# A change to a kernel

A Trainium2 kernel in raw Bass. Each change is traced through the code before it is run; then its result is given, and at the end why.

## The inputs

From the reference program:

~~~python
kernel_name = 'mk_gnn_resnorm_d2_gnn_r8_6b898e'
~~~

The reference program's inputs, by name, type and shape:

~~~text
x: float32 [6250, 128]
src: int32 [100000]
dst: int32 [100000]
edge_attr_32: float32 [100000, 32]
L0_gnn_W1: float32 [128, 16]
L0_gnn_b1: float32 [16]
L0_gnn_R1: float32 [128, 16]
L0_gnn_W2: float32 [16, 128]
L0_gnn_b2: float32 [128]
L0_gnn_R2: float32 [16, 128]
L1_gnn_W1: float32 [160, 256]
L1_gnn_b1: float32 [256]
L1_gnn_g1: float32 [256]
L1_gnn_be1: float32 [256]
L1_gnn_W2: float32 [256, 128]
L1_gnn_b2: float32 [128]
L1_gnn_Wu: float32 [256, 128]
L1_gnn_bu: float32 [128]
L1_gnn_gu: float32 [128]
L1_gnn_beu: float32 [128]
~~~

## The kernel

This version passes the check below. Parts that the changes do not touch are left out, as marked.

~~~python
import concourse.bass as bass
from concourse import mybir
from contextlib import ExitStack
P = 128
G = 8
GE = G * P
WIN = 128
CH = 7
CN = CH * P
W = 14
B = 9
PARTS = 3
def gnn(nc, x, src, dst, ea, A, out):
    f32, bf16, i32 = mybir.dt.float32, mybir.dt.bfloat16, mybir.dt.int32
    ALU, ACT, AX = mybir.AluOpType, mybir.ActivationFunctionType, mybir.AxisListType
    N, C = x.shape
    E, EC = ea.shape
    H0 = A["L0_W1"].shape[1]
    H1 = A["L1_W1"].shape[1]
    HH = H1 // P
# ... lines 21 to 23 left out
    NT = -(-N // P)
    NCH = NT // CH
    NP = NT * P
    TAIL = N - (NT - 1) * P
    TW = 64
    ONE = PARTS * H0
    QW = H1 + EC
    RW = QW + 1
    SUMW = NP + WIN
    EPS = 1e-5
    INVALID = 1.0e6
    TC = ONE + 1
# ... lines 36 to 54 left out
    tab3 = nc.dram_tensor("tab_x1", (NP, RW), f32, kind="Internal").ap()
    ctx = ExitStack()
    with ctx:
        def sb(name, shape, dt=f32):
            return ctx.enter_context(nc.sbuf_tensor(name, shape, dt))
        def sem(name):
            return ctx.enter_context(nc.semaphore(name))
        sums = sb("sums", [P, HH, SUMW])
        x1s = sb("x1s", [P, NT, C])
        ux = sb("ux", [P, NT, C])
        xr = sb("xr", [P, NT, H0])
        hs = sb("hs", [P, NT, H0])
        deg = sb("deg", [P, NT])
        invdeg = sb("invdeg", [P, NT])
# ... lines 69 to 81 left out
        ident = sb("ident", [P, P])
        iota = sb("iota", [P, WIN], bf16)
        S = sb("S", [TC, H0 + 1])
        WR1 = sb("WR1", [C, 2 * H0])
        WR2 = sb("WR2", [2 * H0 + 1, C])
        b1b = sb("b1b", [P, H0])
        WA = sb("WA", [C, QW + C])
        WAc = sb("WAc", [C, H1])
        WQ = sb("WQ", [P, QW])
        rowA = sb("rowA", [P, QW])
        b1c = sb("b1c", [P, H1])
        be1b = sb("be1b", [P, H1])
        bub, gub, beub = sb("bub", [P, C]), sb("gub", [P, C]), sb("beub", [P, C])
        W2Wu = sb("W2Wu", [P, HH, C])
        b2Wu = sb("b2Wu", [P, C])
        epsb = sb("epsb", [P, 1])
        idx = [sb(f"idx{u}", [P, G], i32) for u in range(2)]
        zbanks = [ctx.enter_context(nc.psum_tensor(f"banks{2 * b}", [P, 1024], f32)) for b in range(3)]
        banks = [zbanks[b // 2][:, b % 2 * 512:(b % 2 + 1) * 512] for b in range(6)]
        banks += [ctx.enter_context(nc.psum_tensor(f"bank{b}", [P, 512], f32)) for b in (6, 7)]
        with ExitStack() as tmp:
            def ts_(name, shape, dt=f32):
                return tmp.enter_context(nc.sbuf_tensor(name, shape, dt))
# ... lines 105 to 124 left out
            s_v = sem("s_v")
# ... lines 126 to 171 left out
                    def link(ins):
                        n[0] += 1
                        ins.then_inc(s_v, 1)
                        v.wait_ge(s_v, n[0])
# ... lines 176 to 258 left out
        def need(eng, s, value):
            if not isinstance(value, int) or value > 0:
                eng.wait_ge(s, value)
        def each(eng, n, first=1):
            def run(body):
                for i in range(first):
                    body(i)
                with eng.Fori(first, n) as i:
                    body(i)
            return run
# ... lines 269 to 274 left out
        def chain(eng, s, start):
            n = [0]
            def link(ins):
                n[0] += 1
                ins.then_inc(s, 1)
                eng.wait_ge(s, start + n[0])
            return link, n
        SPLIT = 2 * PARTS - 2
        def split(link, tab, source, r):
            for k in range(PARTS - 1):
                part = tab[:, :, k * H0:(k + 1) * H0]
                link(nc.vector.tensor_copy(part, source))
                link(nc.vector.tensor_tensor(out=r[:], in0=source, in1=part, op=ALU.subtract))
                source = r[:]
            return nc.vector.tensor_copy(tab[:, :, (PARTS - 1) * H0:PARTS * H0], source)
        with ExitStack() as tmp:
            def ts2(name, shape, dt=f32):
                return tmp.enter_context(nc.sbuf_tensor("c_" + name, shape, dt))
# ... lines 293 to 308 left out
            s_col, s_pool, s_v = sem("c_col"), sem("c_pool"), sem("c_v")
            s_mm, s_rows_, s_rowsb, s_st, s_T = (sem("c_" + a) for a in "mm rows rowsb st T".split())
# ... lines 311 to 313 left out
                def _(sp):
                    for to, of in ((dcol, dst), (scol, src)):
                        sp.dma_start(to[:, 0:NBLK - 1, :], of[EA:EA + (NBLK - 1) * BR * P].rearrange(
                            "(k r e) -> r k e", k=NBLK - 1, e=P)).then_inc(s_col, 16)
                        first = EA + (NBLK - 1) * BR * P
                        sp.dma_start(to[0:LASTC, NBLK - 1, :],
                                     of[first:first + LASTC * P].rearrange("(r e) -> r e", e=P)).then_inc(s_col, 16)
                        sp.dma_start(to[LASTC:BR, NBLK - 1, :],
                                     of[E - P:E][None, :].broadcast_to((BR - LASTC, P))).then_inc(s_col, 16)
# ... lines 323 to 325 left out
                    def link(ins):
                        n[0] += 1
                        ins.then_inc(s_pool, 1)
                        pool.wait_ge(s_pool, n[0])
# ... lines 330 to 416 left out
        rows_of = lambda tab, i: tab[bass.ds(i * CN, CN), :].rearrange("(t p) c -> p t c", p=P)
        tiles = lambda bank, k, w: banks[bank][:, 0:k * w].rearrange("p (k c) -> p k c", c=w)
        def load_nodes(sp, to, i, s_loaded):
            sp.dma_start(to[:], rows_of(x, i)).then_inc(s_loaded, 16)
# ... lines 421 to 426 left out
        with ExitStack() as tmp:
            xc = tmp.enter_context(nc.sbuf_tensor("n1_xc", [P, CH, C], f32))
            xT = tmp.enter_context(nc.sbuf_tensor("n1_xT", [P, CH, P], f32))
            tab = tmp.enter_context(nc.sbuf_tensor("n1_tab", [P, CH, TW], bf16))
            r = tmp.enter_context(nc.sbuf_tensor("n1_r", [P, CH, H0], f32))
            s_x, s_xt, s_xT, s_xTsb, s_p = sem("n1_x"), sem("n1_xt"), sem("n1_xT"), sem("n1_xTsb"), sem("n1_p")
            s_v, s_tab, s_st, s_kept = sem("n1_v"), sem("n1_tab"), sem("n1_st"), sem("n1_kept")
            with nc.Block() as block:
                @block.sync
                def _(sp):
                    def store(i):
                        sp.wait_ge(s_tab, i + 1)
                        sp.dma_start(rows_of(tab1, i), tab[:]).then_inc(s_st, 16)
                    @each(sp, NCH - 1)
                    def _(i):
                        need(sp, s_xT, i)
                        load_nodes(sp, xc, i, s_x)
                        store(i)
# ... lines 445 to 449 left out
                def _(pe):
                    @each(pe, NCH)
                    def _(i):
                        pe.wait_ge(s_x, 16 * i + 16)
# ... lines 454 to 464 left out
                def _(act):
                    @each(act, NCH)
                    def _(i):
                        act.wait_ge(s_xT, i + 1)
                        need(act, s_p, i)
                        nc.scalar.copy(xT[:, 0:4, :], tiles(0, 4, P))
                        nc.scalar.copy(xT[:, 4:CH, :], tiles(1, CH - 4, P)).then_inc(s_xTsb, 1)
                        act.wait_ge(s_tab, i + 1)
                        nc.scalar.copy(table[:, bass.ds(i * CH, CH), :], tab[:]).then_inc(s_kept, 1)
                @block.vector
                def _(v):
                    nc.vector.memset(tab[:], 0.0).then_inc(s_v, 1)
                    v.wait_ge(s_v, 1)
                    nc.vector.memset(tab[:, :, ONE:ONE + 1], 1.0)
                    @each(v, NCH)
                    def _(i):
# ... lines 481 to 487 left out
                        split(link, tab, ps[:, :, 0:H0], r).then_inc(s_tab, 1)
        s_idx = [sem(f"a_idx{u}") for u in range(2)]
        s_rows = [sem(f"a_rows{u}") for u in range(2)]
        s_hot = sem("a_hot")
        s_sum = [sem(f"a_sum{u}") for u in range(2)]
        s_add = [sem(f"a_add{u}") for u in range(2)]
        s_ea = [sem(f"a_ea{u}") for u in range(2)]
        s_eaT, s_eaTsb, s_q, s_s = sem("a_eaT"), sem("a_eaTsb"), sem("a_q"), sem("a_s")
        s_var = [sem(f"a_var{u}") for u in range(2)]
        s_std, s_norm, s_act, s_c, s_rec = sem("a_std"), sem("a_norm"), sem("a_act"), sem("a_c"), sem("a_rec")
# ... lines 498 to 502 left out
                def _(v):
                    for h in halves:
                        nc.vector.memset(sums[0:parts, h, :], 0.0)
                    nc.vector.tensor_copy(rel[:], rel0[:])
                    nc.vector.tensor_copy(base[:], base0[:])
# ... lines 508 to 510 left out
                def _(pool):
                    pool.dma_reset(range(s_rows[0].num, s_rows[1].num + 1))
                    for s in s_rows:
                        pool.sem_clear(s)
                @block.vector
                def _(v):
                    for s in of_pass:
                        v.sem_clear(s)
                    nc.vector.tensor_scalar(rel[:], rel[:], float(WIN), None, ALU.subtract)
                    nc.vector.tensor_scalar(base[:], base[:], WIN, N, ALU.add, ALU.min)
# ... lines 521 to 523 left out
        def gather(table, rows, u, w, idx, s_rows):
            nc.gpsimd.nop(nofuse=True)
            for j in range(G):
                nc.gpsimd.indirect_dma_start(
                    out=rows[u][:, j, :], out_offset=None, in_=table[:, :],
                    in_offset=bass.IndirectOffsetOnAxis(ap=idx[u][:, j:j + 1], axis=0)).then_inc(s_rows[u], 16)
# ... lines 530 to 534 left out
        def sum_pass0(table, half, rows, hot):
            with nc.Block() as block:
                @block.sync
                def _(sp):
                    @each(sp, NG // 2 - 1)
                    def _(i):
                        for u in range(2):
                            load_indices(sp, i, u, False)
                    load_indices(sp, NG // 2 - 1, 0, False)
                    load_indices(sp, NG // 2 - 1, 1, True)
                @block.gpsimd
                def _(pool):
                    @each(pool, NG // 2)
                    def _(i):
                        for u in range(2):
                            pool.wait_ge(s_idx[u], 16 * i + 16)
                            need(pool, s_sum[u], i)
                            gather(table, rows, u, TW, idx, s_rows)
                @block.vector
                def _(v):
                    @each(v, NG // 2)
                    def _(i):
# ... lines 557 to 559 left out
                        for u in range(2):
                            at = v.value_load(base[0:1, bass.ds(2 * i + u, 1)], min_val=0, max_val=N)
# ... lines 562 to 564 left out
                            nc.vector.tensor_tensor(out=to, in0=to, in1=banks[u][0:TW, 0:WIN],
                                                    op=ALU.add).then_inc(s_add[u], 1)
# ... lines 567 to 584 left out
        f_oh, f_z, f_act, f_app, f_out, f_place, f_add = (
            sem("f_" + a) for a in "oh z act app out place add".split())
        f_idx = [sem(f"f_idx{u}") for u in range(4)]
        f_rows = [sem(f"f_rows{u}") for u in range(4)]
        f_hot, f_sum, f_gadd = sem("f_hot"), sem("f_sum"), sem("f_gadd")
# ... lines 590 to 594 left out
        def fast_pass(tab_dram, half, rows, idxs, hot, lo_hot, comp_hot, counts, sumsb, place, zb):
# ... lines 596 to 601 left out
            with nc.Block() as block:
                @block.sync
                def _(sp):
                    def load(g, u, k):
                        need(sp, f_rows[u], 16 * G * k)
                        sp.dma_start(idxs[u][:], src_of(g * GE)).then_inc(f_idx[u], 16)
                    @each(sp, IT)
                    def _(i):
                        for u in range(4):
                            load(4 * i + u, u, i)
                    load(4 * IT, 0, IT)
                @block.gpsimd
                def _(pool):
                    def group(g, u, k):
                        pool.wait_ge(f_idx[u], 16 * k + 16)
                        need(pool, f_sum, g - 3)
                        gather(tab_dram, rows, u, TW, idxs, f_rows)
                    @each(pool, IT)
                    def _(i):
                        for u in range(4):
                            group(4 * i + u, u, i)
                    group(4 * IT, 0, IT)
# ... lines 624 to 696 left out
                def keep_sums(v, t, s):
# ... lines 698 to 701 left out
                    nc.vector.tensor_copy(sumsb[s][:], OUT[0:B * W, 0:TC]).then_inc(f_out, 1)
                def add(v, start, batches, groups, done):
# ... lines 704 to 706 left out
                    nc.vector.tensor_tensor(out=to, in0=to, in1=NODE[0:TC, 0:WIN], op=ALU.add).then_inc(done, 1)
# ... lines 708 to 754 left out
                def _(pool):
                    pool.dma_reset(range(f_rows[0].num, f_rows[3].num + 1))
                    for s in f_rows:
                        pool.sem_clear(s)
                @block.vector
                def _(v):
                    for s in of_fast:
                        v.sem_clear(s)
        def hidden_stage():
            with ExitStack() as tmp:
                sc = tmp.enter_context(nc.sbuf_tensor("n2_sc", [TC, CN], f32))
                tab = tmp.enter_context(nc.sbuf_tensor("n2_tab", [P, CH, TW], bf16))
# ... lines 767 to 769 left out
                s_sc, s_m, s_v, s_tab, s_st, s_kept = (sem("n2_" + a) for a in "sc m v tab st kept".split())
                with nc.Block() as block:
                    @block.sync
                    def _(sp):
                        @each(sp, NCH)
                        def _(i):
                            sp.wait_ge(s_tab, i + 1)
                            sp.dma_start(rows_of(tab2, i), tab[:]).then_inc(s_st, 16)
                        sp.wait_ge(s_st, 16 * NCH)
                    @block.scalar
                    def _(act):
                        @each(act, NCH)
                        def _(i):
                            need(act, s_m, i)
                            nc.scalar.copy(sc[:], sums[0:TC, 0, bass.ds(i * CN, CN)]).then_inc(s_sc, 1)
                            act.wait_ge(s_tab, i + 1)
                            nc.scalar.copy(table[:, bass.ds(i * CH, CH), :], tab[:]).then_inc(s_kept, 1)
                    @block.tensor
                    def _(pe):
                        @each(pe, NCH)
                        def _(i):
                            pe.wait_ge(s_sc, i + 1)
                            need(pe, s_tab, i)
                            for k in range(CH):
                                last = nc.tensor.matmul(banks[2][:, k * 32:k * 32 + H0 + 1], sc[:, k * P:(k + 1) * P],
                                                        S[:], start=True, stop=True)
                            last.then_inc(s_m, 1)
                    @block.vector
                    def _(v):
                        nc.vector.memset(tab[:], 0.0).then_inc(s_v, 1)
                        v.wait_ge(s_v, 1)
                        nc.vector.memset(tab[:, :, ONE:ONE + 1], 1.0)
                        steps = 6 + SPLIT
                        @each(v, NCH)
                        def _(i):
                            v.wait_ge(s_m, i + 1)
                            ps = tiles(2, CH, 32)
                            at = bass.ds(i * CH, CH)
                            link, n = chain(v, s_v, 1 + i * steps)
                            nc.vector.tensor_copy(deg[:, at], ps[:, :, H0])
                            link(nc.vector.tensor_scalar(inv[:], ps[:, :, H0], 1.0, None, ALU.max))
                            link(nc.vector.reciprocal(inv[:], inv[:]))
                            nc.vector.tensor_copy(invdeg[:, at], inv[:])
                            link(nc.vector.tensor_tensor(out=h[:], in0=ps[:, :, 0:H0],
                                                         in1=inv[:, :].unsqueeze(2).broadcast_to((P, CH, H0)),
                                                         op=ALU.mult))
                            link(nc.vector.tensor_tensor(out=h[:], in0=h[:], in1=xr[:, at, :], op=ALU.add))
                            link(nc.vector.tensor_scalar(h[:], h[:], 0.0, None, ALU.max))
                            link(nc.vector.tensor_copy(hs[:, at, :], h[:]))
                            need(v, s_st, 16 * i)
                            need(v, s_kept, i)
                            split(link, tab, h[:], r).then_inc(s_tab, 1)
                            assert n[0] == steps
        def x1_stage():
# ... lines 824 to 943 stand in the diff
            link(last)
            nc.vector.nop(nofuse=True)
            for k in range(CH):
                last = nc.vector.bn_aggr(ag[:, k, :], st[:, k, :])
            last.then_inc(s_done, 1)
        def normalize(to, u, ag, rstd):
            for k in range(CH):
                last = nc.vector.tensor_scalar(to[:, k, :], u[:, k, :], ag[:, k, 0:1], rstd[:, k:k + 1],
                                               ALU.subtract, ALU.mult)
            return last
        def sum_pass1(rows, ebuf, eaT, s, hid, hot, prod, var, std, rstd):
            QB, TB, AB = range(4), 4, (5, 6)
            with nc.Block() as block:
                @block.sync
                def _(sp):
                    def load(i, u, last):
                        load_indices(sp, i, u, last)
                        need(sp, s_var[u], i)
                        sp.dma_start(ebuf[u][:], ea_of(LAST if last else (2 * i + u) * GE)).then_inc(s_ea[u], 16)
                    @each(sp, NG // 2 - 1)
                    def _(i):
                        for u in range(2):
                            load(i, u, False)
                    load(NG // 2 - 1, 0, False)
                    load(NG // 2 - 1, 1, True)
                @block.gpsimd
                def _(pool):
                    @each(pool, NG // 2)
                    def _(i):
                        for u in range(2):
                            pool.wait_ge(s_idx[u], 16 * i + 16)
                            need(pool, s_var[u], i)
                            gather(tab3, rows, u, RW, idx, s_rows)
# ... lines 977 to 1010 left out
                    def _(k):
                        for u in range(2):
                            products(pe, k, u)
                            turn_edges(pe, k + u, 1 - u)
                            sum_group(pe, k - 1, u)
# ... lines 1016 to 1028 left out
                def deviation(act, k, u):
                    act.wait_ge(s_var[u], k + 1)
                    nc.scalar.activation(std[u][:], var[u][:], ACT.Sqrt, bias=epsb[:], scale=1.0 / H1
                                         ).then_inc(s_std, 1)
                def gelu(act, k, u):
                    g = 2 * k + u
                    for b in range(2):
                        act.wait_ge(s_norm, 2 * g + b + 1)
                        part = hid[u][:, b * G // 2:(b + 1) * G // 2, :]
                        nc.scalar.activation(part, part, ACT.Gelu).then_inc(s_act, 1)
                @block.scalar
                def _(act):
                    keep_turned(act, 0, 0)
                    deviation(act, 0, 0)
                    keep_turned(act, 0, 1)
                    deviation(act, 0, 1)
                    keep_turned(act, 1, 0)
                    gelu(act, 0, 0)
                    with act.Fori(1, NG // 2 - 1) as k:
                        for u in range(2):
                            deviation(act, k, u)
                            keep_turned(act, k + u, 1 - u)
                            gelu(act, k - 1 + u, 1 - u)
                    k = NG // 2 - 1
                    deviation(act, k, 0)
                    keep_turned(act, k, 1)
                    gelu(act, k - 1, 1)
                    deviation(act, k, 1)
                    gelu(act, k, 0)
                    gelu(act, k, 1)
                def add_rows(v, k, u):
                    g = 2 * k + u
                    need(v, s_norm, 2 * g - 2)
                    v.wait_ge(s_rows[u], 16 * G * k + 16 * G)
                    for j in range(G):
                        v.wait_ge(s_q, G * g + j + 1)
                        nc.vector.tensor_tensor(out=s[u][:, j, :], in0=rows[u][:, j, 0:QW],
                                                in1=banks[QB[j % len(QB)]][:, 0:QW], op=ALU.add).then_inc(s_s, 1)
                    v.wait_ge(s_s, G * g + G)
                    v.wait_ge(s_ea[u], 16 * k + 16)
                    link, _ = chain(v, s_c, 3 * g)
                    link(nc.vector.tensor_tensor(out=prod[:], in0=s[u][:, :, H1:QW],
                                                 in1=ebuf[u][:, :].rearrange("p (j c) -> p j c", c=EC), op=ALU.mult))
                    link(nc.vector.tensor_reduce(var[u][:], prod[:], AX.X, ALU.add))
                    link(nc.vector.tensor_tensor(out=var[u][:], in0=var[u][:], in1=rows[u][:, :, QW], op=ALU.add))
                    nc.vector.tensor_scalar(var[u][:], var[u][:], 0.0, None, ALU.max).then_inc(s_var[u], 1)
                def scale_rows(v, k, u):
                    g = 2 * k + u
                    v.wait_ge(s_std, g + 1)
                    need(v, s_norm, 2 * g)
                    nc.vector.reciprocal(rstd[:], std[u][:]).then_inc(s_rec, 1)
                    v.wait_ge(s_rec, g + 1)
                    for j in range(G):
                        last = nc.vector.scalar_tensor_tensor(out=hid[u][:, j, :], in0=s[u][:, j, 0:H1],
                                                              scalar=rstd[:, j:j + 1], in1=be1b[:], op0=ALU.mult,
                                                              op1=ALU.add)
                        if j % 4 == 3:
                            last.then_inc(s_norm, 1)
                    one_hot(hot, g, u)
                def add_sums(v, k, u):
                    g = 2 * k + u
                    at = v.value_load(base[0:1, bass.ds(g, 1)], min_val=0, max_val=N)
                    v.wait_ge(s_sum[u], k + 1)
                    need(v, s_add[1 - u], k + u)
                    to = sums[:, :, bass.ds(at, WIN)]
                    nc.vector.tensor_tensor(out=to, in0=to, in1=banks[AB[u]][:, 0:HH * WIN].rearrange(
                        "p (h n) -> p h n", h=HH), op=ALU.add).then_inc(s_add[u], 1)
                @block.vector
                def _(v):
                    add_rows(v, 0, 0)
                    add_rows(v, 0, 1)
                    scale_rows(v, 0, 0)
                    @from_one(v, NG // 2)
                    def _(k):
                        for u in range(2):
                            add_rows(v, k, u)
                            scale_rows(v, k - 1 + u, 1 - u)
                            add_sums(v, k - 1, u)
# ... lines 1107 to 1110 left out
        def update_stage():
            with ExitStack() as tmp:
                def t(name, shape, dt=f32):
                    return tmp.enter_context(nc.sbuf_tensor("n4_" + name, shape, dt))
                sc = t("sc", [P, HH, CN])
                u1, w, y = t("u", [P, CH, C]), t("w", [P, CH, C]), t("y", [P, CH, C])
                st, ag, std = t("st", [P, CH, 6]), t("ag", [P, CH, 2]), t("std", [P, CH])
                s_sc, s_m, s_v, s_var, s_std, s_g, s_gd, s_y, s_st, s_stt = (
                    sem("n4_" + a) for a in "sc m v var std g gd y st stt".split())
                with nc.Block() as block:
                    @block.sync
                    def _(sp):
                        @each(sp, NCH - 1)
                        def _(i):
                            sp.wait_ge(s_y, i + 1)
                            sp.dma_start(rows_of(out, i), y[:]).then_inc(s_st, 16)
                        sp.wait_ge(s_y, NCH)
                        first = (NCH - 1) * CN
                        sp.dma_start(out[first:first + (CH - 1) * P, :].rearrange("(t p) c -> p t c", p=P),
                                     y[:, 0:CH - 1, :]).then_inc(s_st, 16)
                        sp.dma_start(out[N - TAIL:N, :], y[0:TAIL, CH - 1, :]).then_inc(s_stt, 16)
                        sp.wait_ge(s_st, 16 * NCH)
                        sp.wait_ge(s_stt, 16)
                    @block.scalar
                    def _(act):
                        @each(act, NCH)
                        def _(i):
                            need(act, s_m, i)
                            nc.scalar.copy(sc[:], sums[:, :, bass.ds(i * CN, CN)]).then_inc(s_sc, 1)
                            for n in range(2):
                                act.wait_ge(s_var, 2 * i + n + 1)
                                nc.scalar.activation(std[:], ag[:, :, 1], ACT.Sqrt, bias=epsb[:]).then_inc(s_std, 1)
# ... lines 1143 to 1146 left out
                    def _(pe):
                        @each(pe, NCH)
                        def _(i):
                            pe.wait_ge(s_sc, i + 1)
# ... lines 1151 to 1156 left out
                            last.then_inc(s_m, 1)
                    @block.vector
                    def _(v):
                        steps = 9
                        @each(v, NCH)
                        def _(i):
                            link, n = chain(v, s_v, i * steps)
                            v.wait_ge(s_m, i + 1)
# ... lines 1165 to 1169 left out
                            v.wait_ge(s_std, 2 * i + 1)
# ... lines 1171 to 1174 left out
                            nc.vector.tensor_tensor(out=w[:], in0=w[:], in1=beub[:, :].unsqueeze(1).broadcast_to(
                                (P, CH, C)), op=ALU.add).then_inc(s_g, 1)
# ... lines 1177 to 1180 left out
                            v.wait_ge(s_std, 2 * i + 2)
                            link(nc.vector.reciprocal(std[:], std[:]))
                            need(v, s_st, 16 * i)
                            normalize(y, u1, ag, std).then_inc(s_y, 1)
                            assert n[0] == steps, n
        with ExitStack() as tmp:
            def some(n, name, shape, dt=f32):
                return [tmp.enter_context(nc.sbuf_tensor(f"{name}{u}", shape, dt)) for u in range(n)]
            rows, idxs = some(4, "rows0_", [P, G, TW], bf16), some(4, "idx0_", [P, G], i32)
# ... lines 1190 to 1203 left out
                def _(v):
                    for s in range(2):
                        nc.vector.memset(counts[s][:, :, B * W:P], 0.0)
# ... lines 1207 to 1211 left out
        with ExitStack() as tmp:
            def two(name, shape, dt=f32):
                return [tmp.enter_context(nc.sbuf_tensor(f"{name}{u}", shape, dt)) for u in range(2)]
            rows, ebuf, eaT = two("rows1_", [P, G, RW]), two("ebuf", [P, G * EC]), two("eaT", [P, 2, P])
            s, hid, hot = two("s", [P, G, QW]), two("hid", [P, G, H1]), two("hot1_", [P, G, WIN])
            var, std = two("var", [P, G]), two("std", [P, G])
            prod = tmp.enter_context(nc.sbuf_tensor("prod", [P, G, EC], f32))
            rstd = tmp.enter_context(nc.sbuf_tensor("rstd", [P, G], f32))
# ... lines 1220 to 1240 left out
~~~

## The check

Each version is built for the chip and then run in the instruction-level simulator with its race detector on. The run must end, and the outputs must be finite and agree with the reference within bounds. A version can fail by a data race, a semaphore race, a deadlock, NaN or inf, wrong values, a read of memory that it has not written, or a refusal by the build. The simulator fills memory that was never written with NaN and refuses most reads of bytes that still belong to an earlier tile.

## Change 1, to the kernel above

~~~diff
--- before.py
+++ after.py
@@ -824,120 +824,211 @@
             with ExitStack() as tmp:
                 def t(name, shape, dt=f32):
                     return tmp.enter_context(nc.sbuf_tensor("n3_" + name, shape, dt))
+                BW = QW + C + H1
+                CUT = 4
                 sc, xc, z = t("sc", [TC, CN]), t("xc", [P, CH, C]), t("z", [P, CH, 2 * H0])
                 zT = t("zT", [2 * H0 + 1, CH, P])
                 u1, st, ag = t("u", [P, CH, C]), t("st", [P, CH, 6]), t("ag", [P, CH, 2])
                 std, x1c, x1T = t("std", [P, CH]), t("x1c", [P, CH, C]), t("x1T", [P, CH, P])
-                tab, pc, junk = t("tab", [P, CH, RW]), t("pc", [P, H1]), t("junk", [P, H1])
-                uxc, degc, sq = t("uxc", [P, C]), t("degc", [P, CH]), t("sq", [P, 1])
+                tab, junk, degc = t("tab", [P, CH, RW]), t("junk", [P, H1]), t("degc", [P, CH])
+                rest, part = t("rest", [1, BW]), t("part", [1, PARTS, BW], bf16)
+                bias = t("bias", [PARTS, BW], bf16)
+                ones3 = t("ones3", [PARTS, P], bf16)
                 s_sc, s_x, s_xt, s_m, s_z, s_zT, s_zTsb = (sem("n3_" + a) for a in "sc x xt m z zT zTsb".split())
-                s_u, s_v, s_var, s_std, s_x1, s_x1T, s_x1Tsb = (
-                    sem("n3_" + a) for a in "u v var std x1 x1T x1Tsb".split())
-                s_wa, s_ev, s_st = (sem("n3_" + a) for a in "wa ev st".split())
+                s_u, s_ud, s_v, s_var, s_std, s_x1, s_x1T, s_x1Tsb = (
+                    sem("n3_" + a) for a in "u ud v var std x1 x1T x1Tsb".split())
+                s_part, s_bias, s_wa, s_tab, s_ux, s_kept, s_split, s_st = (
+                    sem("n3_" + a) for a in "part bias wa tab ux kept split st".split())
                 with nc.Block() as block:
                     @block.sync
                     def _(sp):
                         def store(i):
-                            sp.wait_ge(s_ev, CH * (i + 1))
-                            sp.dma_start(rows_of(tab3, i), tab[:]).then_inc(s_st, 16)
-                        @each(sp, NCH - 1)
+                            sp.wait_ge(s_tab, CH * i + CUT)
+                            rows = rows_of(tab3, i)
+                            sp.dma_start(rows[:, 0:CUT, :], tab[:, 0:CUT, :]).then_inc(s_st, 16)
+                            sp.wait_ge(s_tab, CH * i + CH)
+                            sp.dma_start(rows[:, CUT:CH, :], tab[:, CUT:CH, :]).then_inc(s_st, 16)
+                        load_nodes(sp, xc, 0, s_x)
+                        sp.wait_ge(s_part, 1)
+                        for k in range(PARTS):
+                            sp.dma_start(bias[k:k + 1, :], part[:, k, :]).then_inc(s_bias, 16)
+                        @each(sp, NCH - 2)
                         def _(i):
-                            need(sp, s_x1, i)
-                            load_nodes(sp, xc, i, s_x)
+                            sp.wait_ge(s_ud, i + 1)
+                            load_nodes(sp, xc, i + 1, s_x)
                             store(i)
-                        sp.wait_ge(s_x1, NCH - 1)
+                        sp.wait_ge(s_ud, NCH - 1)
                         load_last_nodes(sp, xc, s_xt, s_x)
+                        store(NCH - 2)
                         store(NCH - 1)
-                        sp.wait_ge(s_st, 16 * NCH)
+                        sp.wait_ge(s_st, 32 * NCH)
+                    def copy_sums(act, i):
+                        need(act, s_m, i)
+                        nc.scalar.copy(sc[:], sums[0:TC, 1, bass.ds(i * CN, CN)]).then_inc(s_sc, 1)
+                    def copy_zT(act, i):
+                        act.wait_ge(s_zT, i + 1)
+                        nc.scalar.copy(zT[0:2 * H0, 0:4, :], tiles(0, 4, P)[0:2 * H0])
+                        nc.scalar.copy(zT[0:2 * H0, 4:CH, :], tiles(1, CH - 4, P)[0:2 * H0]).then_inc(s_zTsb, 1)
+                    def deviation(act, i):
+                        act.wait_ge(s_var, i + 1)
+                        nc.scalar.activation(std[:], ag[:, :, 1], ACT.Sqrt, bias=epsb[:]).then_inc(s_std, 1)
+                    def keep_table(act, i, some):
+                        for k in some:
+                            act.wait_ge(s_wa, i * CH + k + 1)
+                            nc.scalar.copy(tab[:, k, 0:QW], banks[4 + 2 * (k % 2)][:, 0:QW])
+                            nc.scalar.activation(junk[:], banks[5 + 2 * (k % 2)][:, 0:H1], ACT.Square,
+                                                 accum_out=tab[:, k, QW:RW]).then_inc(s_tab, 1)
+                    def act_step(act, i, front):
+                        if front:
+                            copy_sums(act, i + 1)
+                        act.wait_ge(s_x1T, i + 1)
+                        need(act, s_wa, CH * i)
+                        nc.scalar.copy(x1T[:, 0:4, :], tiles(0, 4, P))
+                        nc.scalar.copy(x1T[:, 4:CH, :], tiles(1, CH - 4, P)).then_inc(s_x1Tsb, 1)
+                        need(act, s_st, 32 * i)
+                        keep_table(act, i, range(0, 2))
+                        if front:
+                            copy_zT(act, i + 1)
+                        keep_table(act, i, range(2, 6))
+                        if front:
+                            deviation(act, i + 1)
+                        keep_table(act, i, range(6, CH))
                     @block.scalar
                     def _(act):
-                        @each(act, NCH)
+                        copy_sums(act, 0)
+                        copy_zT(act, 0)
+                        deviation(act, 0)
+                        @each(act, NCH - 1)
                         def _(i):
-                            need(act, s_m, i)
-                            nc.scalar.copy(sc[:], sums[0:TC, 1, bass.ds(i * CN, CN)]).then_inc(s_sc, 1)
-                            act.wait_ge(s_zT, i + 1)
-                            nc.scalar.copy(zT[0:2 * H0, 0:4, :], tiles(0, 4, P)[0:2 * H0])
-                            nc.scalar.copy(zT[0:2 * H0, 4:CH, :], tiles(1, CH - 4, P)[0:2 * H0]).then_inc(s_zTsb, 1)
-                            act.wait_ge(s_var, i + 1)
-                            nc.scalar.activation(std[:], ag[:, :, 1], ACT.Sqrt, bias=epsb[:]).then_inc(s_std, 1)
-                            act.wait_ge(s_x1T, i + 1)
-                            nc.scalar.copy(x1T[:, 0:4, :], tiles(0, 4, P))
-                            nc.scalar.copy(x1T[:, 4:CH, :], tiles(1, CH - 4, P)).then_inc(s_x1Tsb, 1)
+                            act_step(act, i, True)
+                        act_step(act, NCH - 1, False)
+                    def sum_parts(pe, i):
+                        pe.wait_ge(s_sc, i + 1)
+                        need(pe, s_ud, i)
+                        for k in range(CH):
+                            last = nc.tensor.matmul(banks[2][:, k * H0:(k + 1) * H0], sc[:, k * P:(k + 1) * P],
+                                                    S[:, 0:H0], start=True, stop=True)
+                        last.then_inc(s_m, 1)
+                    def turn_z(pe, i):
+                        pe.wait_ge(s_z, i + 1)
+                        for k in range(CH):
+                            last = nc.tensor.transpose(banks[k // 4][0:2 * H0, k % 4 * P:(k % 4 + 1) * P],
+                                                       z[:, k, :], ident[:])
+                        last.then_inc(s_zT, 1)
+                    def z_products(pe, i):
+                        pe.wait_ge(s_zTsb, i + 1)
+                        for k in range(CH):
+                            last = nc.tensor.matmul(banks[2 + k // 4][:, k % 4 * C:(k % 4 + 1) * C], zT[:, k, :],
+                                                    WR2[:], start=True, stop=True)
+                        last.then_inc(s_u, 1)
+                    def table_products(pe, i, some):
+                        for k in some:
+                            if k != 1:
+                                need(pe, s_tab, i * CH + max(k - 1, 0))
+                                need(pe, s_ux, i * CH + max(k - 1, 0))
+                            by_gamma, plain = banks[4 + 2 * (k % 2)], banks[5 + 2 * (k % 2)]
+                            nc.tensor.matmul(by_gamma[:, 0:QW + C], ones3[:], bias[:, 0:QW + C], start=True, stop=False)
+                            nc.tensor.matmul(by_gamma[:, 0:QW + C], x1T[:, k, :], WA[:], start=False, stop=True)
+                            nc.tensor.matmul(plain[:, 0:H1], ones3[:], bias[:, QW + C:BW], start=True, stop=False)
+                            nc.tensor.matmul(plain[:, 0:H1], x1T[:, k, :], WAc[:], start=False,
+                                             stop=True).then_inc(s_wa, 1)
+                    def pe_step(pe, i, front):
+                        if front:
+                            sum_parts(pe, i + 1)
+                        pe.wait_ge(s_x1, i + 1)
+                        for k in range(CH):
+                            last = nc.tensor.transpose(banks[k // 4][:, k % 4 * P:(k % 4 + 1) * P], x1c[:, k, :],
+                                                       ident[:])
+                        last.then_inc(s_x1T, 1)
+                        pe.wait_ge(s_x1Tsb, i + 1)
+                        table_products(pe, i, range(0, 2))
+                        if front:
+                            turn_z(pe, i + 1)
+                        table_products(pe, i, range(2, 4))
+                        if front:
+                            z_products(pe, i + 1)
+                        table_products(pe, i, range(4, CH))
                     @block.tensor
                     def _(pe):
-                        @each(pe, NCH)
+                        sum_parts(pe, 0)
+                        turn_z(pe, 0)
+                        z_products(pe, 0)
+                        pe.wait_ge(s_bias, 16 * PARTS)
+                        @each(pe, NCH - 1)
                         def _(i):
-                            pe.wait_ge(s_sc, i + 1)
-                            need(pe, s_ev, CH * i)
-                            for k in range(CH):
-                                last = nc.tensor.matmul(banks[2][:, k * H0:(k + 1) * H0], sc[:, k * P:(k + 1) * P],
-                                                        S[:, 0:H0], start=True, stop=True)
-                            last.then_inc(s_m, 1)
-                            pe.wait_ge(s_z, i + 1)
-                            for k in range(CH):
-                                last = nc.tensor.transpose(banks[k // 4][0:2 * H0, k % 4 * P:(k % 4 + 1) * P],
-                                                           z[:, k, :], ident[:])
-                            last.then_inc(s_zT, 1)
-                            pe.wait_ge(s_zTsb, i + 1)
-                            for k in range(CH):
-                                last = nc.tensor.matmul(banks[3 + k // 4][:, k % 4 * C:(k % 4 + 1) * C], zT[:, k, :],
-                                                        WR2[:], start=True, stop=True)
-                            last.then_inc(s_u, 1)
-                            pe.wait_ge(s_x1, i + 1)
-                            for k in range(CH):
-                                last = nc.tensor.transpose(banks[k // 4][:, k % 4 * P:(k % 4 + 1) * P], x1c[:, k, :],
-                                                           ident[:])
-                            last.then_inc(s_x1T, 1)
-                            pe.wait_ge(s_x1Tsb, i + 1)
-                            for k in range(CH):
-                                if k >= 2:
-                                    pe.wait_ge(s_ev, i * CH + k - 1)
-                                nc.tensor.matmul(banks[5 + k % 2][:, 0:QW + C], x1T[:, k, :], WA[:], start=True,
-                                                 stop=True)
-                                b = (7, 2)[k % 2]
-                                nc.tensor.matmul(banks[b][:, 0:H1], x1T[:, k, :], WAc[:], start=True,
-                                                 stop=True).then_inc(s_wa, 1)
+                            pe_step(pe, i, True)
+                        pe_step(pe, NCH - 1, False)
+                    @block.gpsimd
+                    def _(pool):
+                        @each(pool, NCH)
+                        def _(i):
+                            pool.wait_ge(s_x1, i + 1)
+                            nc.gpsimd.tensor_copy(x1s[:, bass.ds(i * CH, CH), :], x1c[:]).then_inc(s_kept, 1)
+                    def make_z(v, i):
+                        at = bass.ds(i * CH, CH)
+                        v.wait_ge(s_m, i + 1)
+                        nc.vector.tensor_copy(z[:, :, H0:2 * H0], hs[:, at, :])
+                        nc.vector.tensor_tensor(out=z[:, :, 0:H0], in0=tiles(2, CH, H0),
+                                                in1=invdeg[:, at].unsqueeze(2).broadcast_to((P, CH, H0)),
+                                                op=ALU.mult).then_inc(s_z, 1)
+                    LINKS = 3
+                    def variance(v, i):
+                        link, n = chain(v, s_v, LINKS * i)
+                        v.wait_ge(s_u, i + 1)
+                        v.wait_ge(s_x, 16 * i + 16)
+                        nc.vector.tensor_tensor(out=u1[:, 0:4, :], in0=tiles(2, 4, C), in1=xc[:, 0:4, :], op=ALU.add)
+                        nc.vector.tensor_tensor(out=u1[:, 4:CH, :], in0=tiles(3, CH - 4, C),
+                                                in1=xc[:, 4:CH, :], op=ALU.add).then_inc(s_ud, 1)
+                        v.wait_ge(s_ud, i + 1)
+                        moments(link, u1, st, ag, s_var)
+                        return link, n
+                    def make_x1(v, i, link, n):
+                        v.wait_ge(s_std, i + 1)
+                        link(nc.vector.reciprocal(std[:], std[:]))
+                        need(v, s_kept, i)
+                        v.wait_ge(s_var, i + 1)
+                        link(normalize(x1c, u1, ag, std))
+                        nc.vector.tensor_copy(degc[:], deg[:, bass.ds(i * CH, CH)]).then_inc(s_x1, 1)
+                        assert n[0] == LINKS
+                    def keep_ux(v, i, some):
+                        for k in some:
+                            v.wait_ge(s_wa, i * CH + k + 1)
+                            nc.vector.scalar_tensor_tensor(
+                                out=ux[:, bass.ds(i * CH + k, 1), :], in0=b2Wu[:, :].unsqueeze(1),
+                                scalar=degc[:, k:k + 1],
+                                in1=banks[4 + 2 * (k % 2)][:, QW:QW + C].unsqueeze(1), op0=ALU.mult,
+                                op1=ALU.add).then_inc(s_ux, 1)
+                    def dve_step(v, i, front):
+                        if front:
+                            make_z(v, i + 1)
+                        keep_ux(v, i, range(0, 4))
+                        if front:
+                            state = variance(v, i + 1)
+                        keep_ux(v, i, range(4, CH))
+                        if front:
+                            v.wait_ge(s_ux, (i + 1) * CH)
+                            make_x1(v, i + 1, *state)
                     @block.vector
                     def _(v):
                         nc.vector.memset(zT[2 * H0:2 * H0 + 1, :, :], 1.0)
-                        steps = 3 + 3 * CH
-                        @each(v, NCH)
+                        nc.vector.memset(ones3[:], 1.0)
+                        nc.vector.tensor_copy(rest[:, 0:QW], rowA[0:1, :])
+                        nc.vector.tensor_copy(rest[:, QW:QW + C], bub[0:1, :])
+                        nc.vector.tensor_copy(rest[:, QW + C:BW], b1c[0:1, :]).then_inc(s_split, 1)
+                        v.wait_ge(s_split, 1)
+                        for k in range(PARTS - 1):
+                            nc.vector.tensor_copy(part[:, k, :], rest[:]).then_inc(s_split, 1)
+                            v.wait_ge(s_split, 2 * k + 2)
+                            nc.vector.tensor_tensor(out=rest[:], in0=rest[:], in1=part[:, k, :],
+                                                    op=ALU.subtract).then_inc(s_split, 1)
+                            v.wait_ge(s_split, 2 * k + 3)
+                        nc.vector.tensor_copy(part[:, PARTS - 1, :], rest[:]).then_inc(s_part, 1)
+                        make_z(v, 0)
+                        make_x1(v, 0, *variance(v, 0))
+                        @each(v, NCH - 1)
                         def _(i):
-                            link, n = chain(v, s_v, i * steps)
-                            at = bass.ds(i * CH, CH)
-                            v.wait_ge(s_m, i + 1)
-                            nc.vector.tensor_copy(z[:, :, H0:2 * H0], hs[:, at, :])
-                            nc.vector.tensor_copy(degc[:], deg[:, at])
-                            nc.vector.tensor_tensor(out=z[:, :, 0:H0], in0=tiles(2, CH, H0),
-                                                    in1=invdeg[:, at].unsqueeze(2).broadcast_to((P, CH, H0)),
-                                                    op=ALU.mult).then_inc(s_z, 1)
-                            v.wait_ge(s_u, i + 1)
-                            v.wait_ge(s_x, 16 * i + 16)
-                            nc.vector.tensor_tensor(out=u1[:, 0:4, :], in0=tiles(3, 4, C), in1=xc[:, 0:4, :], op=ALU.add)
-                            link(nc.vector.tensor_tensor(out=u1[:, 4:CH, :], in0=tiles(4, CH - 4, C),
-                                                         in1=xc[:, 4:CH, :], op=ALU.add))
-                            moments(link, u1, st, ag, s_var)
-                            v.wait_ge(s_std, i + 1)
-                            link(nc.vector.reciprocal(std[:], std[:]))
-                            normalize(x1c, u1, ag, std).then_inc(s_x1, 1)
-                            v.wait_ge(s_x1, i + 1)
-                            nc.vector.tensor_copy(x1s[:, at, :], x1c[:])
-                            need(v, s_st, 16 * i)
-                            for k in range(CH):
-                                v.wait_ge(s_wa, i * CH + k + 1)
-                                by_gamma, plain = banks[5 + k % 2], banks[(7, 2)[k % 2]]
-                                nc.vector.tensor_tensor(out=tab[:, k, 0:QW], in0=by_gamma[:, 0:QW], in1=rowA[:],
-                                                        op=ALU.add)
-                                nc.vector.tensor_tensor(out=pc[:], in0=plain[:, 0:H1], in1=b1c[:], op=ALU.add)
-                                link(nc.vector.scalar_tensor_tensor(out=uxc[:], in0=b2Wu[:], scalar=degc[:, k:k + 1],
-                                                                    in1=bub[:], op0=ALU.mult, op1=ALU.add))
-                                nc.vector.tensor_tensor(out=ux[:, bass.ds(i * CH + k, 1), :],
-                                                        in0=by_gamma[:, QW:QW + C].unsqueeze(1),
-                                                        in1=uxc[:, :].unsqueeze(1), op=ALU.add)
-                                link(nc.vector.tensor_tensor(out=junk[:], in0=pc[:], in1=pc[:], op=ALU.mult))
-                                link(nc.vector.tensor_reduce(sq[:], junk[:], AX.X, ALU.add))
-                                nc.vector.tensor_copy(tab[:, k, QW:RW], sq[:]).then_inc(s_ev, 1)
-                            assert n[0] == steps, n
+                            dve_step(v, i, True)
+                        dve_step(v, NCH - 1, False)
         def moments(link, u, st, ag, s_done):
             for k in range(CH):
                 last = nc.vector.bn_stats(st[:, k, :], u[:, k, :])
~~~

### Trace

1. The hunk, in order.
   - Buffers: `pc`, `uxc` and `sq` go. `rest`, `part`, `bias` and `ones3` come.
   - Semaphores: `s_ud`, `s_part`, `s_bias`, `s_tab`, `s_ux`, `s_kept` and `s_split` come, and `s_ev` goes.
   - SP: loads one chunk ahead, and stores `tab` in two pieces.
   - ACT: `act_step` now evacuates the table banks, with `junk` as the Square output.
   - PE: z products move to banks 2/3 and table products to 4 to 7, with a bias matmul in front.
   - Pool: copies `x1c` to `x1s`.
   - DVE: splits the bias in three, then runs `make_z`, `variance`, `make_x1` and `keep_ux`.

2. Shapes. `x1T` has P partitions against `WA` with C rows, and whole-bank transposes fill it, so C = 128. `tiles(2, 4, C)` is 512 columns and `tiles(3, 3, C)` is 384, each within one bank. `QW + C` was already the matmul width. The bias operands are both bf16 with K = 3 at partition 0, and the fp32 product then adds with `start=False` over the same columns. The first clears the bits and the second accumulates, as the Trainium skill's PSUM page describes.

3. Bias preparation. Three copies fill `rest`, and the last raises `s_split` to 1. For k=0 the copy gives 2, wait 2, subtract gives 3, wait 3. For k=1 it is 4 and 5. The last copy raises `s_part`. SP waits for it and issues three row DMAs; PE waits for 48, the full total. `ones3` is written earlier on DVE, before `s_part`. `rowA`, `bub` and `b1c` were added to every node row before, so row 0 serves. Values agree: `ux` is deg·b2Wu plus the product with `bub` inside.

4. Loads. Load 0, then i = 0..NCH-3 loads chunk i+1 after `s_ud` i+1, then the last load after `s_ud` NCH-1. That makes NCH loads for waits `16 * i + 16`. Each reuse of `xc` follows the add that read it. `load_last_nodes` is left out, but its call is the old one.

5. Stores. Could two DMAs sharing `s_st` satisfy a partial wait? ACT waits for 32·i before writing chunk i. Store i needs `s_tab` at 7i+4, which comes later, so only 2i DMAs can have incremented and 32i means all of them. At the end 32·NCH is the total.

6. Deadlock, trip 0. ACT copies sums 1 (`s_m` 1 is present). PE needs `s_sc` 2 and `s_ud` 1, both present. DVE `make_z(1)` follows. PE transposes x1; ACT copies it; products 0 and 1 go out. PE `turn_z(1)` has `s_z` 2. ACT keeps 0 and 1, then `copy_zT(1)`. PE product 3 needs `s_tab` 2 and `s_ux` 2, both coming. `z_products(1)` gives `s_u` 2, and `variance(1)` runs after `keep_ux` 0..3 with load 1 already issued. Product 6 needs `s_ux` 5 and `s_tab` 5. ACT's deviation comes after keep 5 and gets `s_var` 2. Middle trips repeat this. The last trip has no front parts. No cycle appears.

7. Bank reuse.
   - Banks 4/5 at k=0 wait for all 7i evacuations, which also covers k=1.
   - k=2 waits for 7i+1, k=6 for 7i+5.
   - Bank 2 is protected by `s_ud` and by `s_z`, bank 3 by `s_ud`.
   - Banks 0/1 are protected by `s_x1Tsb` and `s_zTsb`.

   All writes against readers close.

8. DVE buffers. `x1c` is rewritten after `s_kept` i, and PE's reads are ended through `s_wa`. `degc` is rewritten after `s_ux` (i+1)·7. `ag` and `std` are covered by `s_var`, `s_std` and links. Links per chunk: moments, reciprocal, normalize = 3 = `LINKS`. Pool touches SBUF only, which is legal.

9. Do ACT and DVE read one table bank together? `keep_table` reads `banks[4 + 2 * (k % 2)][:, 0:QW]` after `s_wa` i·7+k+1. `keep_ux` waits for the same value and reads columns QW to QW+C of the same bank. No wait stands between these two. The Trainium skill's PSUM page says two engines in one bank and quadrant collide, reads against reads included. For k=0 both are released by `s_wa` 1. DVE may be late in the odd k, yet nothing enforces that. The old code read these banks from DVE alone.

10. Is `junk` ordered? ACT writes it at k=0 and again at k=1. Between them stands only `s_wa` 2, which PE raises without waiting for `s_tab` 1. For k=3 PE waits for `s_tab` 2, covering k=1 but not k=2. Two successive writes therefore have queue order alone. Passing code puts a wait between its two overlapping memsets of `tab` and before rewriting `rstd`. If a checker treats same-engine overlap strictly, this is a second unordered pair.

11. Space. BW is about QW+C+H1, and the new buffers cost a few KiB in a stage whose temporaries are smaller than those of pass 1. No limit is approached on the printed lines.

12. Weighing: counts, bank writes and progress all close. What stays open is the simultaneous ACT and DVE read of banks 4 and 6, on chunk 0 already, and the repeated write of `junk`. Whether the check flags read against read, or in-order writes of one engine, is not settled by the printed lines. If it flags either, a data race is the expected first failure; values would otherwise be right.

Verdict before the run: it fails with a data race (chance of passing: 50 in 100).

### Result

The version failed with a data race.

~~~text
PsumBankConflict: PSUM bank conflict (core 0): Activation READ(banks4) and the earlier DVE READ(banks4) both use PSUM bank 4, partitions 0-31, and nothing orders them: the earlier instruction is DVE instruction #3189 and engine Activation is only synchronized with DVE instructions through #3186.
Prior Instruction I-10339 : DVE TensorScalarPtr wait:S[n3_wa]>=1 out=[dt.float32@ux_set:[[6272, 128], [1, 128]]] in=[dt.float32@b2Wu_set:[[128, 128], [1, 128]], dt.float32@n3_degc_set:[[7, 128], [1, 1]], dt.float32@banks4_set+288:[[1024, 128], [1, 128]]] op0=AluOpType.mult reverse0=False op1=AluOpType.add reverse1=False apply_transpose=False is_tensor_scalar_addr=False is_scalar_tensor_tensor=True is_tensor_tensor_scan=False negate_second_output=False  update:S[n3_ux]++1
Current Instruction I-9892 : ACT TensorCopy wait:S[n3_wa]>=1 out=[dt.float32@n3_tab_set:[[2023, 128], [1, 288]]] in=[dt.float32@banks4_set:[[1024, 128], [1, 288]]] 
~~~

## Trying a fix

Step 9 found it: Activation's copy of `banks4` columns 0-287 and DVE's earlier `keep_ux` read from column 288 both wait only for `n3_wa` >= 1. DVE must wait for ACT's `s_tab`, already raised after its reads. Step 10's `junk` rewrite gets its own wait.

~~~diff
--- before.py
+++ after.py
@@ -877,4 +877,5 @@
                             act.wait_ge(s_wa, i * CH + k + 1)
                             nc.scalar.copy(tab[:, k, 0:QW], banks[4 + 2 * (k % 2)][:, 0:QW])
+                            need(act, s_tab, i * CH + k)
                             nc.scalar.activation(junk[:], banks[5 + 2 * (k % 2)][:, 0:H1], ACT.Square,
                                                  accum_out=tab[:, k, QW:RW]).then_inc(s_tab, 1)
@@ -993,5 +994,5 @@
                     def keep_ux(v, i, some):
                         for k in some:
-                            v.wait_ge(s_wa, i * CH + k + 1)
+                            v.wait_ge(s_tab, i * CH + k + 1)
                             nc.vector.scalar_tensor_tensor(
                                 out=ux[:, bass.ds(i * CH + k, 1), :], in0=b2Wu[:, :].unsqueeze(1),
~~~

ACT now finishes product k before DVE reads its bank, and PE's bank reuse still waits for both. The new edge closes no cycle: ACT needs `s_var` only after keep 5, while DVE needs `s_tab` 4 of the chunk before `variance`. ACT's own count is 7i+k before the Square, so that wait is met. The remaining risk is a later race that the first message hid, such as in left-out helper lines; passing is likelier. Chance of passing: 83 in 100.

The patched version passed the check.

The run confirms that the patched version passes the check; it was not run on a chip. Waiting for `s_tab` cures the fault. It gives up the overlap of `keep_ux` for product k with ACT's Square for the same k, though that reads another bank; a count raised by the copy alone would suffice. The wait added for `junk` is not proven necessary: no run tested either edit alone, and the message shown does not concern `junk`.

## Why change 1 failed

The rule comes from the Trainium skill's PSUM page: ScalarE and VectorE may not use one bank and quadrant at once, reads included, even at disjoint columns. It measured such overlap ending with error 1004 and mostly wrong read data, so on a chip the run can go wrong whenever the two reads overlap. In the passing kernel DVE alone read the table banks.

The trace in hindsight. The trace's verdict was right, and step 9 decided it. The result settles step 12's doubt whether the check flags read against read: it does. It leaves step 10's doubt open: the first report came before any word on `junk`, and the patched version puts a wait before each rewrite, so whether the repeated write alone would be flagged is not run. Step 4 rested on the left-out body of `load_last_nodes`, and said so.

To carry over. When a change lets two of TensorE, ScalarE and VectorE access one PSUM bank in the same 32-partition quadrant, check that waits order the two accesses, even if both only read and their columns are disjoint.
